# A change to a kernel

A Trainium2 kernel in Tile for eight cores. Each change is traced through the code before it is run; then its result is given, and at the end why.

## The inputs

From the reference program:

~~~python
kernel_name = 'mk_prb_d2_jaxref_r4_c83c49'
~~~

The reference program's inputs, by name, type and shape, before any split over the cores:

~~~text
L0_attn_x: bfloat16 [4, 2048, 256]
L0_attn_Wa: bfloat16 [256, 256]
L0_attn_Wx: bfloat16 [256, 256]
L0_attn_ba: bfloat16 [256]
L0_attn_bx: bfloat16 [256]
L0_attn_Lam: bfloat16 [256]
L0_ffn_Wq: bfloat16 [256, 1024]
L0_ffn_bq: bfloat16 [1024]
L0_ffn_Wk: bfloat16 [256, 1024]
L0_ffn_bk: bfloat16 [1024]
L0_ffn_Wv: bfloat16 [256, 1024]
L0_ffn_bv: bfloat16 [1024]
L0_ffn_Wr: bfloat16 [256, 16]
L0_ffn_br: bfloat16 [16]
L0_ffn_Wo: bfloat16 [256, 256]
L0_ffn_bo: bfloat16 [256]
L1_attn_W_q: bfloat16 [256, 256]
L1_attn_b_q: bfloat16 [256]
L1_attn_W_k: bfloat16 [256, 256]
L1_attn_b_k: bfloat16 [256]
L1_attn_W_v: bfloat16 [256, 256]
L1_attn_b_v: bfloat16 [256]
L1_attn_W_o: bfloat16 [256, 256]
L1_attn_b_o: bfloat16 [256]
L1_ffn_W_r: bfloat16 [256, 256]
L1_ffn_W_k: bfloat16 [256, 256]
L1_ffn_W_v: bfloat16 [256, 256]
L1_ffn_mu_r: bfloat16 [256]
L1_ffn_mu_k: bfloat16 [256]
~~~

## The kernel

This version passes the check below. Parts that the changes do not touch are left out, as marked.

~~~python
import math
import numpy as np
from concourse import bass, mybir
from concourse.masks import make_identity
F32 = mybir.dt.float32
BF = mybir.dt.bfloat16
I32 = mybir.dt.int32
U32 = mybir.dt.uint32
AF = mybir.ActivationFunctionType
OP = mybir.AluOpType
ds = bass.ds
LN8 = math.log(8.0)
def input_shard_spec():
    return {
        "L0_attn_x": (("core_a", "core_b"), None, None),
        "L0_attn_Wa": (None, "hbm"),
        "L0_attn_Wx": (None, "hbm"),
        "L0_attn_ba": ("hbm",),
        "L0_attn_bx": ("hbm",),
        "L0_attn_Lam": ("hbm",),
    }
def kernel(tc, ins, outs):
    nc = tc.nc
    out = outs[0]
    ins = {k: v[tuple(slice(None) for _ in v.shape)] for k, v in ins.items()}
    V, S, G, PE = nc.vector, nc.scalar, nc.gpsimd, nc.tensor
    pid = nc.partition_id()
    par = pid % 2
# ... lines 29 to 32 left out
    for p_ in range(2):
        mask_np[p_, :64] = jj_ <= cc_
        mask_np[p_, 64:] = (jj_ <= cc_) if p_ == 1 else (jj_ < cc_)
    me_np = np.zeros((128, 2), np.float32)
    for e_ in range(2):
# ... lines 38 to 41 left out
    with ExitStack() as es:
        cp = es.enter_context(tc.sbuf_pool(name="const", bufs=1))
        ap_ = es.enter_context(tc.sbuf_pool(name="act", bufs=1))
        wp = es.enter_context(tc.sbuf_pool(name="work", bufs=2))
        pp = es.enter_context(tc.psum_pool(name="ps", bufs=1))
        s_es = ExitStack()
        es.callback(s_es.close)
        s_pool = [s_es.enter_context(tc.psum_pool(name="psS0", bufs=3))]
        def psS():
            return s_pool[0].tile([128, 2, 512], F32, name="S", tag="S", bufs=3)
        def psS1():
            return s_pool[0].tile([128, 3, 512], F32, name="S1", tag="S1", bufs=2)
        def switch_spool():
            s_es.close()
            s_pool[0] = s_es.enter_context(tc.psum_pool(name="psS1", bufs=2, reuse_waits="tile"))
        def psA():
            return pp.tile([128, 512], F32, name="acc", tag="acc", bufs=1)
        def psM(shape=(128, 512), dt=F32):
            return pp.tile(list(shape), dt, name="m", tag="m", bufs=1)
        ET = mybir.EngineType
        ms = ExitStack()
        es.callback(ms.close)
        ms.enter_context(tc.manual_schedule(engines={ET.PE, ET.Activation, ET.DVE}))
        PB = 7
        x_all = ap_.tile([128, 2, 8, 256], BF, name="x_all")
        xv = ins["L0_attn_x"].flatten().rearrange("(n p two c) -> p two n c", n=8, p=128, two=2, c=256)
        for a, b in ((0, 2), (2, 4), (4, 8)):
            nc.sync.dma_start(out=x_all[:, 0, a:b, :], in_=xv[:, 0, a:b, :])
            S.dma_start(out=x_all[:, 1, a:b, :], in_=xv[:, 1, a:b, :])
        identf = cp.tile([128, 128], F32, name="identf")
        make_identity(nc, identf[:])
        ident = cp.tile([128, 128], BF, name="ident")
        V.tensor_copy(ident[:], identf[:])
        epad = cp.tile([128, 384], BF, name="epad")
        G.memset(epad[:], 0.0)
        G.tensor_copy(epad[:, 128:256], identf[:])
        ones = cp.tile([128, 128], BF, name="ones")
        G.memset(ones[:], 1.0)
        onesf = cp.tile([128, 128], F32, name="onesf")
        G.memset(onesf[:], 1.0)
        quarter = cp.tile([128, 1], F32, name="quarter")
        G.memset(quarter[:], 0.25)
        wz = wp.tile([128, 512], BF, name="wz", tag="ts0", bufs=2)
# ... lines 85 to 88 left out
        eps = cp.tile([128, 1], F32, name="eps")
        G.memset(eps[:], 1e-5)
        dum = cp.tile([128, 1], F32, name="dum")
        S.activation(dum[:], eps[:], AF.Sqrt)
        hl8 = cp.tile([128, 1], F32, name="hl8")
        G.memset(hl8[:], -0.5 * LN8)
        def load(eng, name, shape, src, dt=BF):
            t = cp.tile(shape, dt, name="c_" + name)
            eng.dma_start(out=t[:], in_=src)
            return t
# ... lines 99 to 103 left out
        rgc = cp.tile([128, 3], BF, name="rgc")
# ... lines 105 to 108 left out
        Wqkv = ap_.tile([128, 3, 2, 1024], BF, name="Wqkv", tag="ev")
# ... lines 110 to 115 left out
        b3 = ap_.tile([1, 3, 1024], BF, name="b3", tag="t6")
        for i, n in enumerate(["L0_ffn_bq", "L0_ffn_bk", "L0_ffn_bv"]):
            nc.sync.dma_start(out=b3[:, i, :], in_=row(ins[n]))
        Wo = load(nc.sync, "Wo", [128, 2, 256], k2(ins["L0_ffn_Wo"][:, :]))
        bo = load(nc.sync, "bo", [1, 256], row(ins["L0_ffn_bo"]))
        W1q = load(nc.sync, "W1q", [128, 2, 256], k2(ins["L1_attn_W_q"][:, :]))
        W1k = load(nc.sync, "W1k", [128, 2, 256], k2(ins["L1_attn_W_k"][:, :]))
        W1v = load(nc.sync, "W1v", [128, 2, 256], k2(ins["L1_attn_W_v"][:, :]))
        W1o = load(nc.sync, "W1o", [128, 2, 256], k2(ins["L1_attn_W_o"][:, :]))
# ... lines 125 to 127 left out
        c1b = cp.tile([128, 5, 2], BF, name="c1b")
# ... lines 129 to 132 left out
        me = load(G, "me", [128, 2], me_d[:, :], F32)
        def newton_rstd(var, n):
            v = wp.tile([128, n], F32, name="nr_v", tag="nr_v%d" % n)
            G.tensor_scalar(v[:], var, 1e-5, None, OP.add)
            ti = wp.tile([128, n], I32, name="nr_t", tag="nr_t%d" % n)
            V.tensor_scalar(ti[:], v[:].bitcast(I32), 1, None, OP.logical_shift_right)
            y = wp.tile([128, n], F32, name="nr_y", tag="nr_y%d" % n)
            V.tensor_scalar(y[:].bitcast(I32), ti[:], -1.0, 1597463007.0, OP.mult, OP.add)
            G.tensor_scalar(v[:], v[:], -0.5, None, OP.mult)
            a = wp.tile([128, n], F32, name="nr_a", tag="nr_a%d" % n)
# ... lines 143 to 148 left out
        ab = cp.tile([128, 3], F32, name="ab")
        am = cp.tile([128, 1], F32, name="am")
        wrf = cp.tile([128, 2, 16], F32, name="wrf")
        G.tensor_copy(wrf[:], Wr[:])
        G.tensor_scalar(ab[:], rgc[:], 0.5, None, OP.mult)
        xnT = ap_.tile([128, 2, 2, 1024], BF, name="xnT", tag="t_xnT")
        xn = ap_.tile([128, 2, 8, 256], BF, name="xn", tag="t_xn")
        mv = cp.tile([128, 2, 8, 2], F32, name="mv")
        ssq = cp.tile([128, 5, 2], F32, name="ssq")
        junk = wp.tile([128, 256], BF, name="junk", tag="ts2", bufs=3)
# ... lines 159 to 162 left out
        for n in range(8):
            for t in range(2):
                if (t, n) not in on_act:
                    st = wp.tile([128, 6], F32, name="bn", tag="bn", bufs=4)
# ... lines 167 to 169 left out
        m2 = cp.tile([128, 5], F32, name="m2")
# ... lines 171 to 175 left out
        sd = cp.tile([128, 16], F32, name="sd")
        S.activation(sd[:].rearrange("p (t n) -> p t n", t=2), mv[:, :, :, 1], AF.Sqrt, bias=eps[:])
        rs = cp.tile([128, 16], F32, name="rs")
        V.reciprocal(rs[:], sd[:])
        nmr = cp.tile([128, 16], F32, name="nmr")
# ... lines 181 to 195 left out
        for t in range(2):
            for n0 in (0, 4):
                tp = s_pool[0].tile([128, 2, 4, 128], BF, name="tpS", tag="S", bufs=3)
# ... lines 199 to 210 left out
        tha = ap_.tile([128, 2, 1024], F32, name="tha", tag="b8a")
        thu = ap_.tile([128, 2, 2, 1024], BF, name="thu", tag="b8d")
        sqbt = ap_.tile([128, 2, 2048], BF, name="sqbt", tag="b8e")
        thx, u = thu[:, 0], thu[:, 1]
        sq, bt = sqbt[:, 0, :], sqbt[:, 1, :]
        atat = ap_.tile([128, 2, 2048], F32, name="atat", tag="b16")
        at, at2 = atat[:, 0, :], atat[:, 1, :]
        def gate(W, o, bi, t):
            ps = psS()
            for h in range(2):
                for k in range(2):
                    PE.matmul(ps[:, h, :], lhsT=W[:, k, :], rhs=xnT[:, k, t, h * 512:(h + 1) * 512],
                              start=(k == 0), stop=(k == 1))
            S.activation(o[:, t, :], ps[:].rearrange("p a b -> p (a b)"), AF.Tanh, bias=ab[:, bi:bi + 1], scale=0.5)
        G.tensor_scalar(am[:], am[:], 0.5, 0.5, OP.mult, OP.add)
        G.tensor_scalar(am[:], am[:], 1.0, None, OP.min)
        xm = cp.tile([128, 2], F32, name="xm")
# ... lines 228 to 231 left out
        rt = cp.tile([1, 64], F32, name="rt")
# ... lines 233 to 236 left out
        idx = cp.tile([1, 8], U32, name="idx")
        V.max_index(idx[:], l8, lg)
        V.tensor_scalar(rt[:, 24:25], l8[:, 0:1], -1.0, None, OP.mult)
        e16 = cp.tile([1, 16], F32, name="e16")
# ... lines 241 to 243 left out
        Wqs = cp.tile([128, 2, 4, 64], BF, name="Wqs")
        Wks = cp.tile([128, 2, 4, 64], BF, name="Wks")
        Wvs = cp.tile([128, 2, 4, 64], BF, name="Wvs")
        bsr = cp.tile([1, 3, 4, 64], BF, name="bsr")
# ... lines 248 to 278 left out
        gb = cp.tile([128, 12], F32, name="gb")
# ... lines 280 to 282 left out
        g2 = cp.tile([128, 2], F32, name="g2")
# ... lines 284 to 286 left out
        QT = ap_.tile([128, 2, 1024], BF, name="QT")
        KT = ap_.tile([128, 2, 2048], BF, name="KT")
        V0 = ap_.tile([128, 16, 256], BF, name="V0")
        def projQ(pr, hlist=(0, 1)):
            for h in hlist:
                ps = psM()
                for k in range(2):
                    PE.matmul(ps[:], lhsT=Wqs[:, k, 2 * pr:2 * pr + 2, :].rearrange("p a b -> p (a b)"),
                              rhs=xnT[:, k, ds(par, 1), h * 512:(h + 1) * 512], start=(k == 0), stop=(k == 1))
                V.tensor_scalar(QT[:, pr, h * 512:(h + 1) * 512], ps[:], bsel[:, 0, pr:pr + 1], g2[:, pr:pr + 1],
                                OP.add, OP.mult)
        def projK(pr, q, ps=None):
            ps = psM() if ps is None else ps
            for k in range(2):
                PE.matmul(ps[:], lhsT=Wks[:, k, 2 * pr:2 * pr + 2, :].rearrange("p a b -> p (a b)"),
                          rhs=xnT[:, k, q // 2, (q % 2) * 512:(q % 2 + 1) * 512], start=(k == 0), stop=(k == 1))
            V.tensor_scalar(KT[:, pr, q * 512:(q + 1) * 512], ps[:], bsel[:, 1, pr:pr + 1], None, OP.add)
        def projV(kt0):
            ps = psM((128, 2, 256))
            for q in range(2):
                kt = kt0 + q
                for k in range(2):
                    PE.matmul(ps[:, q, :], lhsT=xnT[:, k, kt // 8, (kt % 8) * 128:(kt % 8 + 1) * 128],
                              rhs=Wvs[:, k, :, :].rearrange("p a b -> p (a b)"), start=(k == 0), stop=(k == 1))
            V.tensor_copy(V0[:, kt0:kt0 + 2, :], ps[:])
# ... lines 312 to 337 left out
        for kt in (4, 8, 12):
# ... lines 339 to 344 left out
        yt = ap_.tile([128, 2048], BF, name="yt", tag="t6")
        yown = ap_.tile([128, 1024], BF, name="yown")
        yrec = ap_.tile([128, 1024], BF, name="yrec")
        ytv = yt[:].rearrange("p (i two) -> p two i", two=2)
        RG = [list(range(8))]
        def bcast(ev, mine, rep):
            with tc.collective(replica_groups=RG, shared_outs=[ev], sems=1) as cc:
                (recv,) = cc.sems
                cc.remote_dma_broadcast_einops(ev, mine, remote_sem=recv, repeat=rep)
                cc.wait_inc(recv, 16, acquire=[ev])
        def rg_sqrt():
            S.activation(sq, at2, AF.Sqrt, bias=quarter[:], scale=-0.25)
        def rg_bt(t):
            sl = slice(t * 1024, (t + 1) * 1024)
            V.tensor_tensor(bt[:, sl], sq[:, sl], u.rearrange("p t i -> p (t i)")[:, sl], OP.mult)
        def rg_scan(q):
            sl = slice(q * 512, (q + 1) * 512)
            V.tensor_tensor_scan(yt[:, sl], at[:, sl], bt[:, sl], 0.0 if q == 0 else yt[:, q * 512 - 1:q * 512],
                                 OP.mult, OP.add)
        def rg_send():
            ysend = ap_.tile([128, 1024], BF, name="ysend", tag="b8a")
            V.tensor_copy(ysend[:], ytv[:, ds(1 - par, 1), :].rearrange("p o i -> p (o i)"))
            G.tensor_copy(yown[:], ytv[:, ds(par, 1), :].rearrange("p o i -> p (o i)"))
            yev = ap_.tile([128, 8, 1024], BF, name="yev", tag="ev", bufs=1)
            bcast(yev[:], ysend[:], "R p f -> S p R f")
            G.tensor_copy(yrec[:], yev[:, ds(partner, 1), :].rearrange("p o i -> p (o i)"))
        bvg = cp.tile([128, 2], BF, name="bvg")
        crow = cp.tile([1, 256], BF, name="crow")
        c1 = cp.tile([128, 5, 2], F32, name="c1")
        crow1 = cp.tile([1, 256], BF, name="crow1")
        FT = [cp.tile([128, 2, 256], BF, name="FT%d" % i) for i in range(3)]
        WrT, WkT, WvT = FT
        def prep_rows():
            V.tensor_tensor(bvg[:], bsel[:, 2, :], gall[:, 4:6], OP.mult)
            G.tensor_copy(c1[:], c1b[:])
            ps = psM()
            for pr in range(2):
                PE.matmul(ps[0:1, 0:256], lhsT=bvg[:, pr:pr + 1], rhs=Wo[:, pr, :], start=(pr == 0),
                          stop=(pr == 1), skip_group_check=True)
            for k in range(2):
                PE.matmul(ps[0:1, 256:512], lhsT=c1b[:, 2, k:k + 1], rhs=W1o[:, k, :], start=(k == 0),
                          stop=(k == 1), skip_group_check=True)
            V.tensor_tensor(crow[:], ps[0:1, 0:256], bo[:], OP.add)
            V.tensor_tensor(crow1[:], ps[0:1, 256:512], b1o[:], OP.add)
        def prep_w(wi):
            W, WT = (Fr, Fk, Fv)[wi], FT[wi]
            tp = psM((128, 2, 2, 128), BF)
            for dblk in range(2):
                for cblk in range(2):
                    PE.transpose(tp[:, cblk, dblk, :], W[:, dblk, cblk * 128:(cblk + 1) * 128], ident[:])
            V.tensor_scalar(WT[:].rearrange("p k (d c) -> p k d c", d=2), tp[:], 0.5 if wi == 2 else 1.0, None,
                            OP.mult)
        rexp = []
        for e in range(2):
            r_ = cp.tile([128, 4, 4, 32], BF, name="rexp%d" % e)
            G.memset(r_[:], 0.0)
            rexp.append(r_)
        L = {}
        def alloc_l1():
            L["x1"] = ap_.tile([128, 8, 256], F32, name="x1", tag="b8d")
            L["xn1T"] = ap_.tile([128, 2, 16, 2, 64], BF, name="xn1T", tag="t_xnT")
            L["ppad"] = ap_.tile([128, 2, 1025], BF, name="ppad", tag="b8e")
            G.memset(L["ppad"][:, :, 0:1], 0.0)
            L["K1T"] = ap_.tile([128, 2, 2048], BF, name="K1T", tag="t_xn")
            L["Q1T"] = ap_.tile([128, 2, 2, 1024], BF, name="Q1T", tag="b8a")
            L["V1"] = ap_.tile([128, 16, 8, 64], BF, name="V1", tag="b16")
            V.memset(L["V1"][:, :, :, 16:48], 0.0)
            V.memset(L["V1"][:, :, :, 16:17], 1.0)
            V.memset(L["V1"][:, :, :, 32:33], 1.0)
        hi, lo, lo1, lo2 = [], [], [], []
        clock = [0.0, 0.0]
        last = {}
        phase = [0]
        queues = (("hi", hi), ("lo", lo), ("lo1", lo1), ("lo2", lo2))
        def bg(lst, delay, fn, tag=None):
            if not lst:
                for nm, q in queues:
                    if q is lst:
                        last[nm] = max(last.get(nm, -1e9), clock[0])
            lst.append((delay, fn, tag))
        def pop(nm, q):
            _, fn, _ = q.pop(0)
            last[nm] = clock[0]
            fn()
        def run_bg(n):
            for _ in range(n):
                for nm, q in queues[:3 + phase[0]]:
                    if q and clock[0] >= last.get(nm, -1e9) + q[0][0]:
                        pop(nm, q)
                        break
        def require(tag):
            for nm, q in queues:
                while any(t[2] == tag for t in q):
                    pop(nm, q)
        def flush(q):
            while q:
                q.pop(0)[1]()
        OnTs = {}
        pend = []
        def drain(k):
            while len(pend) > k:
                pend.pop(0)()
        def units0(c, pr):
            st = {}
            if pr == 0:
                OnTs[c] = wp.tile([128, 2, 512], BF, name="OnT", tag="OnT")
            OnT = OnTs[c]
            def mk(kt):
                def emS():
                    s = psS()
                    for hh in range(2):
                        PE.matmul(s[:, hh, :], lhsT=KT[64 * hh:64 * hh + 64, pr, kt * 128:(kt + 1) * 128],
                                  rhs=QT[64 * hh:64 * hh + 64, pr, c * 512:(c + 1) * 512], start=True, stop=True,
                                  tile_position=(64 * hh, 0))
                    return s
                def emE(s):
                    P = wp.tile([128, 3, 512], BF, name="P", tag="P", bufs=PB)
                    S.activation(P[:, 0:2, :], s[:], AF.Exp)
                    pend.append(lambda: tree(P))
                    return P
                def tree(P):
                    stack = st.setdefault("stk", [])
                    stack.append(P[:, 0:2, :])
                    k = kt + 1
                    for n in range({2: 1, 4: 2, 6: 1, 8: 3, 10: 1, 12: 3, 14: 2, 16: 2}.get(k, 0)):
                        b_, a_ = stack.pop(), stack.pop()
                        lev = min(n, 2)
                        o = wp.tile([128, 2, 512], BF, name="ts%d" % lev, tag="ts%d" % lev, bufs=2 if lev < 2 else 3)
                        (G if n == 0 and k in (4, 8) else V).tensor_tensor(o[:], a_, b_, OP.add)
                        stack.append(o[:])
                    if k == 16:
                        st["T"] = stack[0]
                def emPV(P):
                    if kt == 0:
                        st["O"] = psA()
                    O = st["O"]
                    for hh in range(2):
                        j = 2 * pr + hh
                        PE.matmul(O[64 * hh:64 * hh + 64, :], lhsT=V0[:, kt, j * 64:(j + 1) * 64], rhs=P[:, hh, :],
                                  start=(kt == 0), stop=(kt == 15), skip_group_check=True,
# ... lines 485 to 487 left out
                    if kt == 15:
                        drain(0)
                        O_sb = wp.tile([128, 512], F32, name="O_sb", tag="O_sb")
                        V.tensor_copy(O_sb[:], O[:])
                        rx = wp.tile([128, 8, 64], BF, name="rx", tag="rx")
                        def n1():
                            T = st["T"]
                            nat = psM()
                            for qt in range(4):
                                for hh in range(2):
                                    PE.matmul(nat[:, qt * 2 + hh:qt * 2 + hh + 1],
                                              lhsT=T[:, hh, qt * 128:(qt + 1) * 128], rhs=ones[:, 0:1], start=True,
                                              stop=True, skip_group_check=True)
                            rn = wp.tile([128, 8], F32, name="rn", tag="rn")
                            V.reciprocal(rn[:], nat[:, 0:8])
                            V.tensor_copy(rx[:], rn[:, :, None].broadcast_to([128, 8, 64]))
                        def n2():
                            R = psM()
                            for qt in range(4):
                                PE.matmul(R[:, qt * 128:(qt + 1) * 128],
                                          lhsT=rx[:, 2 * qt:2 * qt + 2, :].rearrange("p a b -> p (a b)"),
                                          rhs=ident[:], start=True, stop=True, skip_group_check=True)
                            V.tensor_tensor(OnT[:, pr, :], O_sb[:], R[:], OP.mult)
                            if pr == 1:
                                last["lo"] = clock[0]
                                last["lo1"] = clock[0] + 18000
                                pass
                                post0(c, OnT)
                                if c == 1:
                                    ffn(1)
                        bg(hi, 2600, n1)
                        bg(hi, 1700, n2)
                return emS, emE, emPV, 904
            return [mk(kt) for kt in range(16)]
        own = {}
        def post0(c, OnT):
            q = lo
            vv = wp.tile([128, 4], F32, name="vv1", tag="vv1")
            mv1 = wp.tile([128, 4, 2], F32, name="mv1", tag="mv1")
            own[c] = wp.tile([128, 2, 512], BF, name="xown", tag="xown")
            def pX(n):
                x1 = L["x1"]
                X = psM((128, 2, 256))
                for q_ in range(2):
                    i = 4 * c + n + q_
                    tk = slice((n + q_) * 128, (n + q_ + 1) * 128)
                    for pr in range(2):
                        PE.matmul(X[:, q_, :], lhsT=OnT[:, pr, tk], rhs=Wo[:, pr, :], start=(pr == 0), stop=False)
                    PE.matmul(X[:, q_, :], lhsT=ones[0:1, 0:128], rhs=crow[:], start=False, stop=False)
                    PE.matmul(X[:, q_, :], lhsT=yown[:, i * 128:(i + 1) * 128],
                              rhs=epad[:, ds(128 - 128 * par, 256)], start=False, stop=False)
                    PE.matmul(X[:, q_, :], lhsT=yrec[:, i * 128:(i + 1) * 128],
                              rhs=epad[:, ds(128 * par, 256)], start=False, stop=True)
                i = 4 * c + n
                V.tensor_tensor(x1[:, i:i + 2, :], X[:],
                                x_all[:, ds(par, 1), i:i + 2, :].rearrange("p o n c -> p (o n) c"), OP.add)
                sts = [wp.tile([128, 6], F32, name="bn", tag="bn", bufs=4) for _ in range(2)]
                for q_ in range(2):
                    V.bn_stats(sts[q_][:], x1[:, i + q_, :])
                for q_ in range(2):
                    V.bn_aggr(mv1[:, n + q_, :], sts[q_][:])
            def pT():
                rsl.append(newton_rstd(mv1[:, :, 1], 4))
            def pTa():
                rs = rsl[0]
                for n in range(4):
                    i = 4 * c + n
                    xo = wp.tile([128, 256], BF, name="xo", tag="xo", bufs=4)
                    V.tensor_scalar(xo[:], L["x1"][:, i, :], mv1[:, n, 0:1], rs[:, n:n + 1], OP.subtract, OP.mult)
                    xos.append(xo)
            def pT2():
                tp = psM((128, 2, 4, 128), BF)
                for n in range(4):
                    for k in range(2):
                        PE.transpose(tp[:, k, n, :], xos[n][:, k * 128:(k + 1) * 128], ident[:])
                V.tensor_copy(own[c][:].rearrange("p k (n c) -> p k n c", n=4), tp[:])
                ev = ap_.tile([128, 8, 1024], BF, name="xev", tag="ev", bufs=1)
                bcast(ev[:], own[c][:].rearrange("p k i -> p (k i)"), "R p f -> S p R f")
                evs.append(ev)
            def pC():
# ... lines 568 to 571 left out
                        V.tensor_copy(L["xn1T"][:, k, 8 * c:8 * c + 8, t, :],
                                      evv[:, ds(b2 + t, 1), k, :, :].rearrange("p o kt j -> p (o kt) j"))
                G.tensor_copy(L["ppad"][:, :, 1 + 512 * c:513 + 512 * c],
                              ev[:, ds(partner, 1), :].rearrange("p o (k i) -> p (o k) i", k=2))
                for h in range(2):
                    bg(lo1, 0, lambda h=h: pK(1, h), (c, 1))
                for h in range(2):
                    bg(lo1, 0, lambda h=h: pV(8 * c + 4 * h, 1), (c, 1))
            def pQ(m):
                ps = psM()
                for k in range(2):
                    PE.matmul(ps[:], lhsT=W1q[:, k, m * 128:(m + 1) * 128], rhs=own[c][:, k, :], start=(k == 0),
                              stop=(k == 1))
                qb = wp.tile([128, 512], BF, name="qb", tag="qb")
                V.tensor_scalar(qb[:], ps[:], c1[:, 0, m:m + 1], None, OP.add)
                for e in range(2):
                    G.tensor_scalar(L["Q1T"][:, m, e, c * 512:(c + 1) * 512], qb[:], me[:, e:e + 1], None, OP.mult)
            def pK(m, h):
                ps = psM()
                r0 = 8 * c + 4 * h
                for k in range(2):
                    PE.matmul(ps[:], lhsT=W1k[:, k, m * 128:(m + 1) * 128],
                              rhs=L["xn1T"][:, k, r0:r0 + 4, :, :].rearrange("p a b j -> p (a b j)"),
                              start=(k == 0), stop=(k == 1))
                V.tensor_scalar(L["K1T"][:, m, r0 * 128:(r0 + 4) * 128], ps[:], c1[:, 1, m:m + 1], None, OP.add)
            def pV(kt0, m):
                ps = psM((128, 4, 128))
                for q_ in range(4):
                    for k in range(2):
                        PE.matmul(ps[:, q_, :],
                                  lhsT=L["xn1T"][:, k, kt0 + q_, :, :].rearrange("p b j -> p (b j)"),
                                  rhs=W1v[:, k, m * 128:(m + 1) * 128], start=(k == 0), stop=(k == 1))
                psv = ps[:].rearrange("p q (j e d) -> p q j e d", j=4, e=2)
                for e in range(2):
                    V.tensor_copy(L["V1"][:, kt0:kt0 + 4, 4 * m:4 * m + 4, 48 * e:48 * e + 16], psv[:, :, :, e, :])
            xos, rsl, evs = [], [], []
            for n in (0, 2):
                bg(lo, 900 if n == 0 else 0, lambda n=n: pX(n), (c, 0))
            bg(lo, 0, pT, (c, 0))
            bg(lo, 4400, pTa, (c, 0))
            bg(lo, 900, pT2, (c, 0))
            for m in range(2):
                bg(lo, 900, lambda m=m: pQ(m), (c, m))
            bg(lo, 7200, pC, (c, 0))
            for h in range(2):
                bg(lo, 900 if h == 0 else 0, lambda h=h: pK(0, h), (c, 0))
            for h in range(2):
                bg(lo, 0, lambda h=h: pV(8 * c + 4 * h, 0), (c, 0))
        def ffn(c):
            F = {}
            def f0():
                for nm, tg_ in (("xp", "ts0"), ("df", "ts0"), ("xr", "ts1"), ("xk", "ts1"), ("kk", "ts2")):
                    F[nm] = wp.tile([128, 2, 512], BF, name=nm, tag=tg_, bufs=3 if nm == "kk" else 2)
                xp, df, xr, xk = F["xp"], F["df"], F["xr"], F["xk"]
                G.tensor_copy(xp[:], L["ppad"][:, :, ds(512 * c + par, 512)])
                G.tensor_tensor(df[:], own[c][:], xp[:], OP.subtract)
                for k in range(2):
                    for dst, mu in ((xk, 4), (xr, 3)):
                        G.tensor_scalar(dst[:, k, :], df[:, k, :], c1[:, mu, k:k + 1], None, OP.mult)
                        G.tensor_tensor(dst[:, k, :], dst[:, k, :], xp[:, k, :], OP.add)
            def fk(d):
                xk, kk = F["xk"], F["kk"]
                ps = psM()
                for k in range(2):
                    PE.matmul(ps[:], lhsT=WkT[:, k, d * 128:(d + 1) * 128], rhs=xk[:, k, :], start=(k == 0),
                              stop=(k == 1))
                V.tensor_scalar(kk[:, d, :], ps[:], 0.0, None, OP.max)
                G.tensor_tensor(kk[:, d, :], kk[:, d, :], kk[:, d, :], OP.mult)
            ths = {}
            def fr(n):
                rp = psM((128, 2, 256))
                for q_ in range(2):
                    tk = slice((n + q_) * 128, (n + q_ + 1) * 128)
                    for k in range(2):
                        PE.matmul(rp[:, q_, :], lhsT=F["xr"][:, k, tk], rhs=WrT[:, k, :], start=(k == 0), stop=(k == 1))
                ths[n] = rp
            def fr2(n):
                th = wp.tile([128, 2, 256], BF, name="th", tag="th", bufs=1)
                S.activation(th[:], ths[n][:], AF.Tanh, scale=0.5)
                ths[n] = th
            def fv(n):
                vp = psM((128, 2, 256))
                for q_ in range(2):
                    tk = slice((n + q_) * 128, (n + q_ + 1) * 128)
                    for k in range(2):
                        PE.matmul(vp[:, q_, :], lhsT=F["kk"][:, k, tk], rhs=WvT[:, k, :], start=(k == 0), stop=(k == 1))
                f = wp.tile([128, 2, 256], F32, name="f", tag="f", bufs=1)
                V.scalar_tensor_tensor(f[:], ths[n][:], 1.0, vp[:], OP.add, OP.mult)
                i = 4 * c + n
                if c == 0:
                    for q_ in range(2):
                        finish(i + q_, f[:, q_, :])
                else:
                    G.tensor_tensor(L["x1"][:, i:i + 2, :], L["x1"][:, i:i + 2, :], f[:], OP.add)
            q = lo2
            tg = ("f", c)
            bg(q, 0, f0, tg)
            bg(q, 15000, lambda: fk(0), tg)
            bg(q, 1200, lambda: fk(1), tg)
            for n in (0, 2):
                bg(q, 1200, lambda n=n: fr(n), tg)
                bg(q, 700, lambda n=n: fr2(n), tg)
                bg(q, 700, lambda n=n: fv(n), tg)
        CH = [(0, 512), (512, 384), (896, 128)]
        Ons = {}
        def units1(ci, m, e):
            q0c, wc = CH[ci]
            gi = 2 * m + e
            K1T, Q1T, V1 = L["K1T"], L["Q1T"], L["V1"]
            if gi == 0:
                Ons[ci] = wp.tile([128, 4, 512], BF, name="On", tag="On", bufs=1)
            On = Ons[ci]
            spans = [(kt, max(0, 64 * kt - q0c)) for kt in range((q0c + wc) // 64)]
            nfull = q0c // 64
            full, dg = spans[:nfull + 1], spans[nfull + 1:]
# ... lines 687 to 716 left out
            def mk(ui, gr):
                def view(t):
                    ws = [tot(b) for b in gr]
                    if all(w == ws[0] for w in ws):
                        return t[:, 0:len(gr), 0:ws[0]]
                    return t[:].rearrange("p a b -> p (a b)")[:, 0:sum(ws)]
                def emS():
                    if ui == 0:
                        require((min(ci, 1), m))
                    s = psS1()
                    mx = max(len(b[1]) for b in gr)
                    for si in range(mx):
                        for bi, (j, sp) in enumerate(gr):
                            if si < len(sp):
                                kt, a, o, w = sp[si]
                                PE.matmul(s[:, bi, o:o + w],
                                          lhsT=K1T[32 * j:32 * j + 32, m, kt * 128:(kt + 1) * 128],
                                          rhs=Q1T[32 * j:32 * j + 32, m, e, q0c + a:q0c + a + w],
                                          start=True, stop=True, skip_group_check=True, tile_position=(32 * j, 0))
                    return s
                def emE(s):
                    P = wp.tile([128, 3, 512], BF, name="P", tag="P", bufs=PB)
                    S.activation(view(P), view(s), AF.Exp)
                    bi = 0
                    while bi < len(gr):
                        sp = gr[bi][1]
                        be = bi
                        while be < len(gr) and gr[be][1] == sp:
                            be += 1
                        for kt, a, o, w in sp:
                            d0 = 64 * kt - q0c
                            if d0 < 0 or a >= d0 + 64:
                                continue
                            mo = a - d0
                            mw = min(64 - mo, w)
                            v = P[:, bi:be, o:o + mw]
                            V.tensor_tensor(v, v, maskb[:, None, mo:mo + mw].broadcast_to([128, be - bi, mw]),
                                            OP.mult)
                        bi = be
                    return P
                def emPV(P):
                    if ui == 0:
                        st["O"] = psA()
                    O = st["O"]
                    mx = max(len(b[1]) for b in gr)
                    for si in range(mx):
                        for bi, (j, sp) in enumerate(gr):
                            if si < len(sp):
                                kt, a, o, w = sp[si]
                                st["n"] += 1
                                PE.matmul(O[32 * j:32 * j + 32, a:a + w],
                                          lhsT=V1[:, kt, 4 * m + j, 32 * e:32 * e + 32], rhs=P[:, bi, o:o + w],
                                          start=(j not in seen), stop=(st["n"] > npv - 4), skip_group_check=True,
                                          tile_position=(0, 32 * j))
                                seen.add(j)
                    if ui == len(groups) - 1:
                        norm1(ci, m, e, O, On)
                cols = sum(tot(b) for b in gr)
                return emS, emE, emPV, cols * 0.833 + 51
            return [mk(ui, gr) for ui, gr in enumerate(groups)]
        def finish(i, addend):
            ob = wp.tile([128, 256], BF, name="ob", tag="ob", bufs=3)
            V.tensor_tensor(ob[:], addend, L["x1"][:, i, :], OP.add)
            ev = ap_.tile([128, 8, 256], BF, name="oev", tag="oev", bufs=2)
            bcast(ev[:], ob[:], "R p f -> S p R f")
            nc.sync.dma_start(out=ov[i], in_=ev[:].rearrange("p (b t) f -> p b (t f)", b=4))
        def norm1(ci, m, e, O, On):
            q0c, wc = CH[ci]
            nq = wc // 128
            gi = 2 * m + e
            O_sb = wp.tile([128, 512], F32, name="O_sb", tag="O_sb")
            V.tensor_copy(O_sb[:, 0:wc], O[:, 0:wc])
            x1 = L["x1"]
            def n1():
                nat = psM()
                for qt in range(nq):
                    PE.matmul(nat[:, qt * 4:qt * 4 + 4], lhsT=O_sb[:, qt * 128:(qt + 1) * 128],
                              rhs=identf[:, 16 * (1 - e):128:32], start=True, stop=True, skip_group_check=True)
                rn = wp.tile([128, 4, 4], F32, name="rn1", tag="rn1")
                V.reciprocal(rn[:, 0:nq, :], nat[:, 0:4 * nq].rearrange("p (a b) -> p a b", b=4))
                V.tensor_copy(rexp[e][:, 0:nq, :, 16 * e:16 * e + 16],
                              rn[:, 0:nq, :, None].broadcast_to([128, nq, 4, 16]))
            def n2():
                R = psM()
                for qt in range(nq):
                    PE.matmul(R[:, qt * 128:(qt + 1) * 128],
                              lhsT=rexp[e][:, qt, :, :].rearrange("p a b -> p (a b)"), rhs=ident[:],
                              start=True, stop=True, skip_group_check=True)
                V.tensor_tensor(On[:, gi, 0:wc], O_sb[:, 0:wc], R[:, 0:wc], OP.mult)
            def pj(n):
                if n == 0 and ci > 0:
                    require(("f", 1))
                gs = range(3) if gi == 2 else (3,)
                X = psM()
                tk = slice(n * 128, (n + 1) * 128)
                for a, g_ in enumerate(gs):
                    PE.matmul(X[:, 0:256], lhsT=On[:, g_, tk], rhs=W1o[:, g_ // 2, :], start=(a == 0),
                              stop=(gi == 3))
                if gi == 2:
                    PE.matmul(X[:, 0:256], lhsT=ones[0:1, 0:128], rhs=crow1[:], start=False, stop=True)
                i = q0c // 128 + n
                if gi == 2 or ci == 0:
                    V.tensor_tensor(x1[:, i, :], X[:, 0:256], x1[:, i, :], OP.add)
                else:
                    finish(i, X[:, 0:256])
            bg(hi, 1200, n1)
            bg(hi, 1200, n2)
            if gi >= 2:
                for n in range(nq):
                    bg(hi, 1200 if n == 0 else 0, lambda n=n: pj(n))
                if ci == 0 and gi == 3:
                    phase[0] = 1
                    bg(hi, 0, lambda: (ffn(0), last.__setitem__("lo2", clock[0])))
        ov = out[:, :, :].flatten().rearrange("(b i p f) -> i p b f", b=4, i=8, p=128, f=512)
        bg(lo, 0, lambda: projQ(1, (0,)), "q10")
        for q_ in range(4):
            bg(lo, 0, lambda q_=q_: projK(1, q_), "q10")
        bg(lo, 0, lambda: projQ(0, (1,)), "q2")
        bg(lo, 0, lambda: projQ(1, (1,)), "q2")
        bg(lo, 0, prep_rows, "prep")
        for wi in range(3):
            bg(lo, 0, lambda wi=wi: prep_w(wi), "prep")
        bg(hi, 6500, rg_sqrt, "rg")
        for t in range(2):
            bg(hi, 1800, lambda t=t: rg_bt(t), "rg")
        for q_ in range(4):
            bg(hi, 1000, lambda q_=q_: rg_scan(q_), "rg")
        bg(hi, 0, rg_send, "rg")
        bg(hi, 1800, alloc_l1, "rg")
        last["hi"] = 0.0
        U0 = []
        for c in range(2):
            for pr in range(2):
                U0 += units0(c, pr)
        Ss, Pq = {}, {}
        n0 = len(U0)
        for i in range(3):
            Ss[i] = U0[i][0]()
        U1 = []
        S1 = {}
        for p in range(n0 // 2):
# ... lines 858 to 860 left out
            for i in (2 * p + 3, 2 * p + 4):
                if i < n0:
                    Ss[i] = U0[i][0]()
            if 2 * p + 2 == n0:
                switch_spool()
                for m in range(2):
                    for e in range(2):
                        U1 += units1(0, m, e)
                for i in range(2):
                    S1[i] = U1[i][0]()
            run_bg(1)
            drain(3)
            for i in (2 * p, 2 * p + 1):
                U0[i][2](Pq.pop(i))
            run_bg(1)
            drain(2 if 2 * p + 2 < n0 else 0)
        i = 0
        nch = 1
        Pq1 = {}
        while i < len(U1):
            Pc = U1[i][1](S1.pop(i))
            clock[0] += U1[i][3]
            if i + 2 >= len(U1) and nch < len(CH):
                for m in range(2):
                    for e in range(2):
                        U1 += units1(nch, m, e)
                nch += 1
            if i + 2 < len(U1):
                S1[i + 2] = U1[i + 2][0]()
            run_bg(1 if hi or lo or i % 2 else 0)
            Pq1[i] = Pc
            if i >= 1:
                U1[i - 1][2](Pq1.pop(i - 1))
            run_bg(1 if hi or lo else 0)
            i += 1
        U1[-1][2](Pq1.pop(len(U1) - 1))
        assert not lo and not lo2
        while hi or lo:
            flush(hi)
~~~

## The check

Each version is built for the chip and then run in the instruction-level simulator with its race detector on. The run must end, and the outputs must be finite and agree with the reference within bounds. A version can fail by a data race, a semaphore race, a deadlock, NaN or inf, wrong values, a read of memory that it has not written, or a refusal by the build. The simulator fills memory that was never written with NaN and refuses most reads of bytes that still belong to an earlier tile. Tile gives a tile its slot at its first write; tiles of one tag take their slots in the order in which the code first writes them, while other ready work may be reordered; a deadlock over slots is found when the kernel is built.

## Change 1, to the kernel above

~~~diff
--- before.py
+++ after.py
@@ -46,14 +46,21 @@
         pp = es.enter_context(tc.psum_pool(name="ps", bufs=1))
         s_es = ExitStack()
         es.callback(s_es.close)
-        s_pool = [s_es.enter_context(tc.psum_pool(name="psS0", bufs=3))]
+        s_pool = [s_es.enter_context(tc.psum_pool(name="psS0", bufs=3)), 0,
+                  s_es.enter_context(tc.sbuf_pool(name="pP0", bufs=1))]
         def psS():
             return s_pool[0].tile([128, 2, 512], F32, name="S", tag="S", bufs=3)
         def psS1():
             return s_pool[0].tile([128, 3, 512], F32, name="S1", tag="S1", bufs=2)
+        def tileP():
+            if s_pool[1]:
+                return s_pool[2].tile([128, 3, 512], BF, name="P1", tag="P1", bufs=6)
+            return s_pool[2].tile([128, 2, 512], BF, name="P", tag="P", bufs=9)
         def switch_spool():
             s_es.close()
+            s_pool[1] = 1
             s_pool[0] = s_es.enter_context(tc.psum_pool(name="psS1", bufs=2, reuse_waits="tile"))
+            s_pool[2] = s_es.enter_context(tc.sbuf_pool(name="pP1", bufs=1, reuse_waits="tile"))
         def psA():
             return pp.tile([128, 512], F32, name="acc", tag="acc", bufs=1)
         def psM(shape=(128, 512), dt=F32):
@@ -400,6 +407,19 @@
             G.memset(r_[:], 0.0)
             rexp.append(r_)
         L = {}
+        def pB(i0):
+            require("rg")
+            require("prep")
+            X = psM((128, 2, 256))
+            for q_ in range(2):
+                i = i0 + q_
+                PE.matmul(X[:, q_, :], lhsT=ones[0:1, 0:128], rhs=crow[:], start=True, stop=False)
+                PE.matmul(X[:, q_, :], lhsT=yown[:, i * 128:(i + 1) * 128],
+                          rhs=epad[:, ds(128 - 128 * par, 256)], start=False, stop=False)
+                PE.matmul(X[:, q_, :], lhsT=yrec[:, i * 128:(i + 1) * 128],
+                          rhs=epad[:, ds(128 * par, 256)], start=False, stop=True)
+            V.tensor_tensor(L["x1"][:, i0:i0 + 2, :], X[:],
+                            x_all[:, ds(par, 1), i0:i0 + 2, :].rearrange("p o n c -> p (o n) c"), OP.add)
         def alloc_l1():
             L["x1"] = ap_.tile([128, 8, 256], F32, name="x1", tag="b8d")
             L["xn1T"] = ap_.tile([128, 2, 16, 2, 64], BF, name="xn1T", tag="t_xnT")
@@ -458,13 +478,13 @@
                                   tile_position=(64 * hh, 0))
                     return s
                 def emE(s):
-                    P = wp.tile([128, 3, 512], BF, name="P", tag="P", bufs=PB)
-                    S.activation(P[:, 0:2, :], s[:], AF.Exp)
+                    P = tileP()
+                    S.activation(P[:], s[:], AF.Exp)
                     pend.append(lambda: tree(P))
                     return P
                 def tree(P):
                     stack = st.setdefault("stk", [])
-                    stack.append(P[:, 0:2, :])
+                    stack.append(P[:])
                     k = kt + 1
                     for n in range({2: 1, 4: 2, 6: 1, 8: 3, 10: 1, 12: 3, 14: 2, 16: 2}.get(k, 0)):
                         b_, a_ = stack.pop(), stack.pop()
@@ -515,7 +535,7 @@
                                 post0(c, OnT)
                                 if c == 1:
                                     ffn(1)
-                        bg(hi, 2600, n1)
+                        bg(hi, 5400 if pr == 0 else 2600, n1)
                         bg(hi, 1700, n2)
                 return emS, emE, emPV, 904
             return [mk(kt) for kt in range(16)]
@@ -526,21 +546,18 @@
             mv1 = wp.tile([128, 4, 2], F32, name="mv1", tag="mv1")
             own[c] = wp.tile([128, 2, 512], BF, name="xown", tag="xown")
             def pX(n):
+                require("rg")
+                require(("b", c))
                 x1 = L["x1"]
                 X = psM((128, 2, 256))
                 for q_ in range(2):
                     i = 4 * c + n + q_
                     tk = slice((n + q_) * 128, (n + q_ + 1) * 128)
                     for pr in range(2):
-                        PE.matmul(X[:, q_, :], lhsT=OnT[:, pr, tk], rhs=Wo[:, pr, :], start=(pr == 0), stop=False)
-                    PE.matmul(X[:, q_, :], lhsT=ones[0:1, 0:128], rhs=crow[:], start=False, stop=False)
-                    PE.matmul(X[:, q_, :], lhsT=yown[:, i * 128:(i + 1) * 128],
-                              rhs=epad[:, ds(128 - 128 * par, 256)], start=False, stop=False)
-                    PE.matmul(X[:, q_, :], lhsT=yrec[:, i * 128:(i + 1) * 128],
-                              rhs=epad[:, ds(128 * par, 256)], start=False, stop=True)
+                        PE.matmul(X[:, q_, :], lhsT=OnT[:, pr, tk], rhs=Wo[:, pr, :], start=(pr == 0),
+                                  stop=(pr == 1))
                 i = 4 * c + n
-                V.tensor_tensor(x1[:, i:i + 2, :], X[:],
-                                x_all[:, ds(par, 1), i:i + 2, :].rearrange("p o n c -> p (o n) c"), OP.add)
+                V.tensor_tensor(x1[:, i:i + 2, :], X[:], x1[:, i:i + 2, :], OP.add)
                 sts = [wp.tile([128, 6], F32, name="bn", tag="bn", bufs=4) for _ in range(2)]
                 for q_ in range(2):
                     V.bn_stats(sts[q_][:], x1[:, i + q_, :])
@@ -585,7 +602,7 @@
                 qb = wp.tile([128, 512], BF, name="qb", tag="qb")
                 V.tensor_scalar(qb[:], ps[:], c1[:, 0, m:m + 1], None, OP.add)
                 for e in range(2):
-                    G.tensor_scalar(L["Q1T"][:, m, e, c * 512:(c + 1) * 512], qb[:], me[:, e:e + 1], None, OP.mult)
+                    V.tensor_scalar(L["Q1T"][:, m, e, c * 512:(c + 1) * 512], qb[:], me[:, e:e + 1], None, OP.mult)
             def pK(m, h):
                 ps = psM()
                 r0 = 8 * c + 4 * h
@@ -613,10 +630,29 @@
             for m in range(2):
                 bg(lo, 900, lambda m=m: pQ(m), (c, m))
             bg(lo, 7200, pC, (c, 0))
+            if c == 1:
+                for h in range(2):
+                    bg(lo, 900 if h == 0 else 0, lambda h=h: pK(0, h), (c, 0))
+                for h in range(2):
+                    bg(lo, 0, lambda h=h: pV(8 * c + 4 * h, 0), (c, 0))
+        def wide1():
+            require((0, 0))
+            ps = psS()
             for h in range(2):
-                bg(lo, 900 if h == 0 else 0, lambda h=h: pK(0, h), (c, 0))
-            for h in range(2):
-                bg(lo, 0, lambda h=h: pV(8 * c + 4 * h, 0), (c, 0))
+                for k in range(2):
+                    PE.matmul(ps[:, h, :], lhsT=W1k[:, k, 0:128],
+                              rhs=L["xn1T"][:, k, 4 * h:4 * h + 4, :, :].rearrange("p a b j -> p (a b j)"),
+                              start=(k == 0), stop=(k == 1))
+            V.tensor_scalar(L["K1T"][:, 0, 0:1024], ps[:].rearrange("p a b -> p (a b)"), c1[:, 1, 0:1], None, OP.add)
+            ps = psS()
+            pv = ps[:].rearrange("p a (b c) -> p (a b) c", b=4)
+            for kt in range(8):
+                for k in range(2):
+                    PE.matmul(pv[:, kt, :], lhsT=L["xn1T"][:, k, kt, :, :].rearrange("p b j -> p (b j)"),
+                              rhs=W1v[:, k, 0:128], start=(k == 0), stop=(k == 1))
+            pv = pv.rearrange("p q (j e d) -> p q j e d", j=4, e=2)
+            for e in range(2):
+                V.tensor_copy(L["V1"][:, 0:8, 0:4, 48 * e:48 * e + 16], pv[:, :, :, e, :])
         def ffn(c):
             F = {}
             def f0():
@@ -644,10 +680,12 @@
                     tk = slice((n + q_) * 128, (n + q_ + 1) * 128)
                     for k in range(2):
                         PE.matmul(rp[:, q_, :], lhsT=F["xr"][:, k, tk], rhs=WrT[:, k, :], start=(k == 0), stop=(k == 1))
-                ths[n] = rp
+                th = wp.tile([128, 2, 256], BF, name="th", tag="th", bufs=1)
+                V.tensor_copy(th[:], rp[:])
+                ths[n] = th
             def fr2(n):
-                th = wp.tile([128, 2, 256], BF, name="th", tag="th", bufs=1)
-                S.activation(th[:], ths[n][:], AF.Tanh, scale=0.5)
+                th = ths[n]
+                S.activation(th[:], th[:], AF.Tanh, scale=0.5)
                 ths[n] = th
             def fv(n):
                 vp = psM((128, 2, 256))
@@ -670,7 +708,7 @@
             bg(q, 1200, lambda: fk(1), tg)
             for n in (0, 2):
                 bg(q, 1200, lambda n=n: fr(n), tg)
-                bg(q, 700, lambda n=n: fr2(n), tg)
+                bg(q, 2600, lambda n=n: fr2(n), tg)
                 bg(q, 700, lambda n=n: fv(n), tg)
         CH = [(0, 512), (512, 384), (896, 128)]
         Ons = {}
@@ -735,7 +773,7 @@
                                           start=True, stop=True, skip_group_check=True, tile_position=(32 * j, 0))
                     return s
                 def emE(s):
-                    P = wp.tile([128, 3, 512], BF, name="P", tag="P", bufs=PB)
+                    P = tileP()
                     S.activation(view(P), view(s), AF.Exp)
                     bi = 0
                     while bi < len(gr):
@@ -775,7 +813,7 @@
                 return emS, emE, emPV, cols * 0.833 + 51
             return [mk(ui, gr) for ui, gr in enumerate(groups)]
         def finish(i, addend):
-            ob = wp.tile([128, 256], BF, name="ob", tag="ob", bufs=3)
+            ob = wp.tile([128, 256], BF, name="ob", tag="ob", bufs=6)
             V.tensor_tensor(ob[:], addend, L["x1"][:, i, :], OP.add)
             ev = ap_.tile([128, 8, 256], BF, name="oev", tag="oev", bufs=2)
             bcast(ev[:], ob[:], "R p f -> S p R f")
@@ -784,14 +822,14 @@
             q0c, wc = CH[ci]
             nq = wc // 128
             gi = 2 * m + e
-            O_sb = wp.tile([128, 512], F32, name="O_sb", tag="O_sb")
+            O_sb = wp.tile([128, 512], BF, name="O_sb", tag="O_sb1")
             V.tensor_copy(O_sb[:, 0:wc], O[:, 0:wc])
             x1 = L["x1"]
             def n1():
                 nat = psM()
                 for qt in range(nq):
                     PE.matmul(nat[:, qt * 4:qt * 4 + 4], lhsT=O_sb[:, qt * 128:(qt + 1) * 128],
-                              rhs=identf[:, 16 * (1 - e):128:32], start=True, stop=True, skip_group_check=True)
+                              rhs=ident[:, 16 * (1 - e):128:32], start=True, stop=True, skip_group_check=True)
                 rn = wp.tile([128, 4, 4], F32, name="rn1", tag="rn1")
                 V.reciprocal(rn[:, 0:nq, :], nat[:, 0:4 * nq].rearrange("p (a b) -> p a b", b=4))
                 V.tensor_copy(rexp[e][:, 0:nq, :, 16 * e:16 * e + 16],
@@ -803,27 +841,29 @@
                               lhsT=rexp[e][:, qt, :, :].rearrange("p a b -> p (a b)"), rhs=ident[:],
                               start=True, stop=True, skip_group_check=True)
                 V.tensor_tensor(On[:, gi, 0:wc], O_sb[:, 0:wc], R[:, 0:wc], OP.mult)
-            def pj(n):
+            def pj(n, w):
                 if n == 0 and ci > 0:
                     require(("f", 1))
-                gs = range(3) if gi == 2 else (3,)
-                X = psM()
-                tk = slice(n * 128, (n + 1) * 128)
-                for a, g_ in enumerate(gs):
-                    PE.matmul(X[:, 0:256], lhsT=On[:, g_, tk], rhs=W1o[:, g_ // 2, :], start=(a == 0),
-                              stop=(gi == 3))
-                if gi == 2:
-                    PE.matmul(X[:, 0:256], lhsT=ones[0:1, 0:128], rhs=crow1[:], start=False, stop=True)
+                gs = range(4) if ci == 0 else (range(3) if gi == 2 else (3,))
+                X = psM((128, 2, 256))
+                for q_ in range(w):
+                    tk = slice((n + q_) * 128, (n + q_ + 1) * 128)
+                    for a, g_ in enumerate(gs):
+                        PE.matmul(X[:, q_, :], lhsT=On[:, g_, tk], rhs=W1o[:, g_ // 2, :], start=(a == 0),
+                                  stop=(ci > 0 and gi == 3))
+                    if ci == 0 or gi == 2:
+                        PE.matmul(X[:, q_, :], lhsT=ones[0:1, 0:128], rhs=crow1[:], start=False, stop=True)
                 i = q0c // 128 + n
                 if gi == 2 or ci == 0:
-                    V.tensor_tensor(x1[:, i, :], X[:, 0:256], x1[:, i, :], OP.add)
+                    V.tensor_tensor(x1[:, i:i + w, :], X[:, 0:w, :], x1[:, i:i + w, :], OP.add)
                 else:
-                    finish(i, X[:, 0:256])
+                    for q_ in range(w):
+                        finish(i + q_, X[:, q_, :])
             bg(hi, 1200, n1)
             bg(hi, 1200, n2)
-            if gi >= 2:
-                for n in range(nq):
-                    bg(hi, 1200 if n == 0 else 0, lambda n=n: pj(n))
+            if gi >= (2 if ci else 3):
+                for n in range(0, nq, 2):
+                    bg(hi, 1200 if n == 0 else 0, lambda n=n: pj(n, min(2, nq - n)))
                 if ci == 0 and gi == 3:
                     phase[0] = 1
                     bg(hi, 0, lambda: (ffn(0), last.__setitem__("lo2", clock[0])))
@@ -843,6 +883,8 @@
             bg(hi, 1000, lambda q_=q_: rg_scan(q_), "rg")
         bg(hi, 0, rg_send, "rg")
         bg(hi, 1800, alloc_l1, "rg")
+        for i0 in (0, 2, 4, 6):
+            bg(lo, 0, lambda i0=i0: pB(i0), ("b", i0 // 4))
         last["hi"] = 0.0
         U0 = []
         for c in range(2):
@@ -861,6 +903,8 @@
             for i in (2 * p + 3, 2 * p + 4):
                 if i < n0:
                     Ss[i] = U0[i][0]()
+            if 2 * p + 4 == n0:
+                wide1()
             if 2 * p + 2 == n0:
                 switch_spool()
                 for m in range(2):
@@ -887,11 +931,10 @@
                 nch += 1
             if i + 2 < len(U1):
                 S1[i + 2] = U1[i + 2][0]()
-            run_bg(1 if hi or lo or i % 2 else 0)
             Pq1[i] = Pc
             if i >= 1:
                 U1[i - 1][2](Pq1.pop(i - 1))
-            run_bg(1 if hi or lo else 0)
+            run_bg(1)
             i += 1
         U1[-1][2](Pq1.pop(len(U1) - 1))
         assert not lo and not lo2
~~~

### Trace

1. Hunks, in order.
 - `s_pool` gains a flag and an SBUF pool `pP0`; `tileP()` gives `P` (2x512 BF, 9 bufs) or `P1` (3x512, 6 bufs); `switch_spool` closes both pools and opens `psS1` and `pP1`.
 - `pB(i0)`: row, `yown` and `yrec` matmuls into an `m` bank; first write of `x1`.
 - `units0`: `emE` and `tree` use the whole P; the `n1` delay is 5400 for `pr == 0`.
 - `pX`: two matmuls, then an add onto `x1`.
 - `pQ`: the Q1T write moves from G to V.
 - `pK(0)`/`pV(.,0)` are queued only for c == 1; `wide1` does c == 0 in two `S` tiles.
 - `fr` copies to `th`; `fr2` applies Tanh in place.
 - `ob` has 6 bufs; `O_sb` of `norm1` becomes BF under tag `O_sb1`.
 - `pj(n, w)` handles two rows and, for ci 0, all four heads groups at gi 3.
 - `pB` is queued in `lo`, `wide1` called at `2 * p + 4 == n0`, and one `run_bg` dropped from the last loop.

2. P pool across the switch. n0 = 64, so the switch is at p = 31. Lines 858 to 860 are left out; they stand where units 62 and 63 must take their exp, since `Pq.pop(i)` follows. `s_es.close()` then ends `pP0` while P of 62 and 63 is still to be read by `U0[i][2](Pq.pop(i))` and by pending `tree` lambdas. Does exp of `U1[0]` overwrite them? By rotation, 63 would hold slot 0 (63 = 7*9), bytes 0 to 2047, and P1 slot 0 is bytes 0 to 3071, so overlap is possible. Scheduling happens when the context exits, and a tile's release depends on all its accessors, those traced after the close included. `pP1` has `reuse_waits="tile"`, so the first write of a P1 tile waits for those releases. The exp of `U1[0]` is also traced after the PVs of 62 and 63 and `drain(0)`, so no wait points forward. Whether the builder objects to the late read itself is not shown; this is the open point.

3. Slot count of P. Per p two exps, then `drain(3)`, two PVs, `drain(2)`. At most about four undrained P plus an unpaired one on the stack: under 9. For P1, PV lags one unit, so 2 or 3 of 6. No cycle here.

4. `wide1` slots at p = 30. The emS loop issues 63 only. S tiles 62 and 63 are unread; 61's exp precedes. The first `psS()` takes 61's slot. The second takes the first's after the K1T `tensor_scalar`, or, under rotation, 62's. In the latter case PE waits on exp 62, which needs S 62 (already issued on PE) and a P slot last used by unit 53. Neither lies behind `wide1` on PE, so no deadlock either way.

5. `wide1` data. `require((0, 0))` pops `lo` through `pC` of c = 0, if `post0(0)` has run. `post0(0)` comes from `n2` of (0, pr 1): unit 31 ends at p = 15, +2600 +1700 ns at 1808 ns per p, about p = 18. So `xn1T` rows 0 to 7 are written. K1T columns 0:1024 equal the old r0 = 0 and 4 pieces. `pv` is [128, 8, 128] over two banks; each group has start at k = 0 and stop at k = 1 in sequence, and a later start clears bits, not data, as the Trainium skill's PSUM page states. Shapes out and in are [128, 8, 4, 16].

6. Consumers: ci = 0, m = 0 requires (0, 0) and K1T is written. m = 1 requires (0, 1), held by `lo1`, queued by `pC`. ci = 1 requires (1, 0), which c == 1 still queues as `pK(0, h)` and `pV(8 + 4h, 0)`. Nothing is left unwritten.

7. `pB` order. `lo` holds 11 items before it, delay 0, two runs per p, of which `hi` takes one from p = 3 on, so it comes at p = 8. `rg` is then unfinished; `require("rg")` pops the remaining scan, send and `alloc_l1` in hi order. PE then stalls for `yrec`. Could that wait close a cycle? The send depends on V and G work issued before it, and every core issues the same order; a stall, not a cycle. `crow` comes from `prep_rows`, earlier in the same FIFO. `x1` (tag b8d) follows `thu`, whose `u` was last read in `rg_bt`, printed earlier than the alloc. Projections reading `xnT` in `lo` precede `pB`, and `xn1T` is first written only in `pC`.

8. `pB`/`pX` sums. `pB` writes x + crow + y for i0 = 0, 2, 4, 6; `pX` adds the two OnT matmuls for n = 0, 2 with c = 0, 1. `require(("b", c))` and FIFO give the write before the read. The old sum is kept; one PSUM input per V instruction.

9. `th`. One buffer: `fr(0)` writes, `fr2(0)`, `fv(0)` reads, then `fr(2)` writes. FIFO in `lo2`, so the release precedes the next write. Values are scaled by 0.5 inside Tanh as before; bf16 rounding is small.

10. `pj`. nq = 4: (0, 2), (2, 2). nq = 3: (0, 2), (2, 1). nq = 1: (0, 1). For ci 0, `stop` is False for all four and the crow1 matmul closes. For ci > 0, gi 2 closes by crow1 and gi 3 closes itself. Each part is added once. `On` has one buffer; ci 0's `pj` lies in `hi` ahead of ci 1's `n2`.

11. `O_sb` BF with `ident[:, 16 * (1 - e):128:32]`: four columns 16, 48, 80, 112 for e = 0, where V1's ones column lies; both operands bf16. Tag `O_sb1` has 2 bufs: the third copy on V needs the first group's `n2`. ci 0 has 4 * 2304 = 9216 columns per group, at least 6 units of 1536, so 6 runs for at most 5 hi items; the `n2` is issued in time.

12. `assert not lo and not lo2` with half the runs. After phase 1: ci 1 has 4416 columns * 16 and ci 2 1984 * 16, about 85 us of clock and 70 or more units. `lo2` needs 15000 + 1200 + 1200 + 9000 - 1200 = 25200 ns per ffn, 50400 for both, and about 16 items; hi and `lo1` add some 26. It empties, and `require(("f", 1))` helps.

13. Space: P 21504 to 18432, `O_sb1` +2048, `ob` +1536: +512 bytes net. Const tiles are partly left out, so no total forms.

14. Weighing. No step ended in a fault that the printed lines force. The riskiest new access is the PV and tree read of P after `pP0` closes; `reuse_waits="tile"` on `pP1` with releases over all accessors closes it. A refusal or a race there is the main remaining risk, then the 512 bytes. The forecast is that the version will pass.

Verdict before the run: it passes the check (chance of passing: 66 in 100).

### Result

The version passed the check.

## Why change 1 passed

A near version deadlocked:

~~~text
concourse.bass_interp.DeadlockException: Deadlock detected!
Tile m_3224 (needed by I-3225, InstMatmult from kernel.py::829) is waiting for a slot of tag 'm' (without tag= or offset=, a tile's tag is its name) of pool 'ps' (bufs=1); all of that tag's slots are held by m_3165.
If the tiles on a line above must be live at the same time, raise bufs= for their tag or give some of them another tag.
Core 0, ins I-3226, InstMatmult from kernel.py::829 deadlocked waiting for instruction I-3225, InstMatmult from kernel.py::829 to start in instruction I-3226
[cut]
~~~

From that version to this one:

~~~diff
--- before.py
+++ after.py
@@ -681,8 +681,10 @@
                     for k in range(2):
                         PE.matmul(rp[:, q_, :], lhsT=F["xr"][:, k, tk], rhs=WrT[:, k, :], start=(k == 0), stop=(k == 1))
-                ths[n] = rp
+                th = wp.tile([128, 2, 256], BF, name="th", tag="th", bufs=1)
+                V.tensor_copy(th[:], rp[:])
+                ths[n] = th
             def fr2(n):
-                th = wp.tile([128, 2, 256], BF, name="th", tag="th", bufs=1)
-                S.activation(th[:], ths[n][:], AF.Tanh, scale=0.5)
+                th = ths[n]
+                S.activation(th[:], th[:], AF.Tanh, scale=0.5)
                 ths[n] = th
             def fv(n):
~~~

The place most likely to break is tag `m`, which has one slot (`bufs=1`). In the near version `ths[n] = rp` kept that slot until the Tanh in `fr2`, queued with delay 2600. A full unit adds 1536 * 0.833 + 51, about 1330, so at least two units pass. There is now one `run_bg(1)` per unit, and `run_bg` serves `hi` first.

PE, Activation and DVE are manually scheduled. The message names line 829, by hunk offsets the `nat` matmul of `n1` in `norm1`. It waits for a slot held by m_3165. Of the printed `m` tiles only `rp` has its reader in a later item, and the repair changes only that, so the holder is taken to be `rp`. PE stands there. The releasing Tanh lies on Activation, likely behind an Exp whose `S` matmuls stand behind `nat` on PE. The message does not print that last link.

`V.tensor_copy(th[:], rp[:])`, issued inside `fr`, now releases `rp` before any other item can be popped. Only the SBUF tile `th` is held until `fv`, and its next writer is the next `fr`, later in the same queue. The kernel before the change also had `ths[n] = rp`. There the delay was 700, under one full unit, with a second `run_bg` per unit while `hi` or `lo` held work, and scores are issued two units ahead, so the Tanh likely followed only Exps whose scores PE had already issued. The deciding rule, one `m` slot freed only by its last reader, comes from the code and the message.

On a chip. No chip run of this version is shown, and a pass in the simulator leaves that open.

The trace in hindsight. Step 14 decided it, but on the read of P after the old pool closes. The near run shows a different deciding risk: how long `rp` holds the one `m` slot. Step 9 followed only the buffer of `th` and did not ask why `rp` is copied out.

Step 12 is false in "about 16 items": each `ffn` queues 1 `f0`, 2 `fk` and 3 items for each of two `n`, so 9, and 18 for both. Its 25200 ns recounts correctly, and its "70 or more units" fits a least count of 4 * 12 + 4 * 6 = 72, so the conclusion stands. Its "half the runs" holds only while `hi` or `lo` is non-empty; otherwise the old loop ran one item on odd units alone, and the new one runs more.

Step 2 rested on left-out lines and used slot rotation only to show that an overlap was possible; step 4 covered both slot choices. Step 13 formed no total. The pass settles the late reads of P and the space for this build and for the simulator only.

To carry over. When a deferred-work queue gets a longer delay or fewer pops, check for each one-slot PSUM tile that its last reader is issued before another item of that tag can be popped on the same manually ordered engine.
